# A change to a kernel

A Trainium2 kernel in raw Bass. Each change is traced through the code before it is run; then its result is given, and at the end why.

## The inputs

From the reference program:

~~~python
kernel_name = 'mk_decoder_postln_d4_seqx_r4_11e1e7'
~~~

The reference program's inputs, by name, type and shape:

~~~text
x: float32 [2, 1024, 256]
ctx_1024: float32 [2, 77, 256]
mask_S2_ik0: int32 [77]
mask_BxS2_bf0: bool [2, 77]
mask_Bx1xSxS2_ik1: int32 [2, 1, 1024, 77]
L0_attn_w_i: float32 [256]
L0_attn_w_f: float32 [256]
L0_attn_w_h: float32 [256]
L0_xattn_qkv_w: float32 [768, 256]
L0_xattn_proj_w: float32 [256, 256]
L0_xattn_proj_b: float32 [256]
L0_ffn_W_exp: float32 [256, 1024]
L0_ffn_b_exp: float32 [1024]
L0_ffn_up_weights: float32 [10, 512, 2, 2]
L0_ffn_up_bias: float32 [1024]
L0_ffn_down_weights: float32 [10, 512, 2, 2]
L0_ffn_W_con: float32 [1024, 256]
L0_ffn_b_con: float32 [256]
L0_ffn_down_bias: float32 [256]
L1_attn_Wq: float32 [256, 256]
L1_attn_bq: float32 [256]
L1_attn_Wk: float32 [256, 256]
L1_attn_bk: float32 [256]
L1_attn_Wv: float32 [256, 256]
L1_attn_bv: float32 [256]
L1_attn_Wo: float32 [256, 256]
L1_attn_bo: float32 [256]
L1_xattn_Wq: float32 [256, 256]
L1_xattn_Wk: float32 [256, 256]
L1_xattn_Wv: float32 [256, 256]
L1_xattn_Wo: float32 [256, 256]
L1_ffn_Wr: float32 [256, 8]
L1_ffn_Wg: float32 [8, 256, 512]
L1_ffn_Wu: float32 [8, 256, 512]
L1_ffn_Wd: float32 [8, 512, 256]
L1_ffn_Sg: float32 [256, 512]
L1_ffn_Su: float32 [256, 512]
L1_ffn_Sd: float32 [512, 256]
L2_attn_Wq: float32 [16, 16]
L2_attn_Wk: float32 [16, 16]
L2_attn_Wv: float32 [16, 16]
L2_attn_W_out: float32 [256, 256]
L2_attn_b_out: float32 [256]
L2_xattn_Wq: float32 [256, 64]
L2_xattn_bq: float32 [64]
L2_xattn_Wk: float32 [256, 64]
L2_xattn_bk: float32 [64]
L2_ffn_gate_W: float32 [256, 8]
L2_ffn_W1: float32 [8, 256, 128]
L2_ffn_b1: float32 [8, 128]
L2_ffn_W2: float32 [8, 128, 256]
L2_ffn_b2: float32 [8, 256]
L2_ffn_Ws1: float32 [256, 128]
L2_ffn_bs1: float32 [128]
L2_ffn_Ws2: float32 [128, 256]
L2_ffn_bs2: float32 [256]
L2_ffn_route_scale: float32 []
L3_attn_Wq: float32 [256, 256]
L3_attn_Wk: float32 [256, 256]
L3_attn_Wv: float32 [256, 256]
L3_attn_Wo: float32 [256, 256]
L3_xattn_Wq: float32 [256, 256]
L3_xattn_Wk: float32 [256, 256]
L3_xattn_Wv: float32 [256, 256]
L3_xattn_Wo: float32 [256, 256]
L3_ffn_router_w: float32 [256, 16]
L3_ffn_router_b: float32 [16]
L3_ffn_w1: float32 [16, 256, 512]
L3_ffn_b1: float32 [16, 512]
L3_ffn_w2: float32 [16, 512, 256]
L3_ffn_b2: float32 [16, 256]
~~~

## The kernel

This version passes the check below. Parts that the changes do not touch are left out, as marked.

~~~python
from contextlib import ExitStack
import concourse.bass as bass
from concourse import mybir
F32 = mybir.dt.float32
F32R = mybir.dt.float32r
BF16 = mybir.dt.bfloat16
I32 = mybir.dt.int32
U8 = mybir.dt.uint8
U32 = mybir.dt.uint32
ALU = mybir.AluOpType
ACT = mybir.ActivationFunctionType
AX = mybir.AxisListType
P = 128
D = 256
KT = D // P
NB = 2
S = 1024
T = NB * S
NT = T // P
CH = 512
NCH = T // CH
M = 77
H = 16
HD = D // H
HU = 4
NU = H // HU
# ... lines 27 to 152 left out
    def copy(eng, to, rows, h, which, rows_of, ready, cols=slice(0, S)):
# ... lines 154 to 167 left out
    def await_copies(eng, half):
        eng.wait_ge(keys_opened[half], copies)
        eng.wait_ge(queries_opened[half], copies)
# ... lines 171 to 200 left out
    def copy(eng, to, rows, h, which, ready, cols=slice(0, S)):
# ... lines 202 to 214 left out
    def await_copies(eng, half):
        if half == 0:
            eng.wait_ge(s.ones_set, 16)
        eng.wait_ge(keys_opened[half], 16 * HU)
        eng.wait_ge(queries_opened[half], 16 * HU)
# ... lines 220 to 222 left out
def row_norm(nc, env, products, rows=None, kept=True, ahead=None, masks=None, route=None, front=None):
    RING = 5 if route or front else 6
    TRING = 2
    LAG = 5
# ... lines 227 to 271 left out
            def turn(t):
                pe.wait_ge(s.normed, t + 1)
                if t >= TRING:
                    pe.wait_ge(s.stored, t - TRING + 1)
                for k in range(KT):
                    mm = pe.transpose(tr_ps[:, t % TRING, k * P:(k + 1) * P], env.x[:, t, k * P:(k + 1) * P], env.ident[:, :])
                mm.then_inc(s.spun, 1)
# ... lines 279 to 383 left out
NS = 10
FOLDS = ("up_low", "up_high", "down_high", "down_low")
def folding(nc, env, st, dram, fold):
    SUB = 32
# ... lines 388 to 394 left out
    spots = sbuf(nc, st, "spots", [P, 2, P // SUB])
# ... lines 396 to 453 left out
    def chain(eng, n):
        high, down = n in (1, 2), n // 2
        y, tmp = small[:, down], part[:, down]
        step, done = (s.d_step, s.down_spread) if down else (s.u_step, s.up_spread)
# ... lines 458 to 477 left out
        to = spread[:, n]
        if high:
            to = to.rearrange("p f (c i) -> p f c i", i=P // SUB)
            a = y.unsqueeze(3).broadcast_to([P, NB8, SUB, P // SUB])
            b = spots[:, 1, :].unsqueeze(1).unsqueeze(1).broadcast_to([P, NB8, SUB, P // SUB])
        else:
            to = to.rearrange("p f (a j) -> p f a j", j=SUB)
# ... lines 485 to 666 left out
def wide_cross(nc, env, dram, loaded):
# ... lines 668 to 673 left out
    with ExitStack() as st:
# ... lines 675 to 688 left out
        with ExitStack() as inner:
# ... lines 690 to 708 left out
            def _(pe):
                def scores(u):
                    if u >= 2:
                        pe.wait_ge(s.sub_done, u - 1)
                    b = u * QT // HT
                    for t in range(QT):
                        tok = (u * QT + t) * P
                        for k in range(KT):
                            mm = pe.matmul(score_ps[:, u % 2, t, 0:M], env.xT[:, k, tok:tok + P], qkT[:, k, b * M:(b + 1) * M],
                                           start=(k == 0), stop=(k == KT - 1), skip_group_check=True)
                    mm.then_inc(s.score_ready, 1)
                def turn(u):
                    pe.wait_ge(s.exp_done, u + 1)
                    if u >= 2:
                        pe.wait_ge(s.turned_kept, u - 1)
                    for t in range(QT):
                        mm = pe.transpose(turn_ps[0:M, u % 2, t, :], pr[:, u, t, :], env.ident[:, :])
                    mm.then_inc(s.turned, 1)
# ... lines 727 to 765 left out
            def _(act):
                def exponent(u):
                    act.wait_ge(s.sub_done, u + 1)
                    act.activation(pr[:, u], sc[:, u % 2], ACT.Exp, scale=scale).then_inc(s.exp_done, 1)
# ... lines 770 to 783 left out
            def _(dve):
                def soften(u):
# ... lines 786 to 788 left out
                    if u >= 2:
                        dve.wait_ge(s.exp_done, u - 1)
                    dve.tensor_tensor(sc[:, u % 2], score_ps[:, u % 2, :, 0:M], last(rowmax[:, u, :], M), ALU.subtract)                       .then_inc(s.sub_done, 1)
                def weigh(u):
                    dve.wait_ge(s.exp_done, u + 1)
                    dve.tensor_reduce(rowsum[:, u, :], pr[:, u], AX.X, ALU.add).then_inc(s.sum_done, 1)
                    dve.wait_ge(s.sum_done, u + 1)
                    dve.reciprocal(inv[:, u, :], rowsum[:, u, :]).then_inc(s.inv_done, 1)
# ... lines 797 to 821 left out
        def proj(pe, t, out, kept):
            b, half, j = t // J // 2, t // J % 2, t % J
            for k in range(KT):
                mm = pe.matmul(out, o[:, b * HT + KT * j + k, half * P:(half + 1) * P], projT[:, k, :], start=(k == 0), stop=False,
                               skip_group_check=True)
            return mm
        row_norm(nc, env, proj, rows=rows, kept=False)
# ... lines 829 to 911 left out
def steps_of(kind, half):
    lo, hi = half * CH, (half + 1) * CH
# ... lines 914 to 921 left out
def self_steps(kind):
# ... lines 923 to 925 left out
    else:
        packs = [(step,) for half in range(S // CH) for step in steps_of(kind, half)]
    return [[(j, lo, hi, sum(h - l for _, l, h in pack[:i])) for i, (j, lo, hi) in enumerate(pack)] for pack in packs]
def self_chunks(kind):
    if kind == "window":
        return [[(t, max(0, t * P - WIN), (t + 1) * P, t % 2 * WINQ) for t in (n, n + 1)] for n in range(0, S // P, 2)]
    out = []
    for half in range(S // CH):
        tiles = range(half * CH // P, (half + 1) * CH // P)
        ends = {t: S if kind == "full" else (t + 1) * P for t in tiles}
        some = [(t, k, min(k + CH, ends[t]), 0) for k in range(0, S, CH) for t in tiles if k < ends[t]]
        out += [[c] for c in sorted(some, key=lambda c: c[1] - c[2])]
    return out
def stacked_attention(nc, env, dram, kind, scale, w_count, front, ahead=None):
    TL = S // P
    HALVES = S // CH
    TH = TL // HALVES
    RING = 3
    SLOTS = 3
    PROBS = 3
    LAG = 2
    steps, chunks = self_steps(kind), self_chunks(kind)
    nS, nC = len(steps), len(chunks)
    units = [(b, u) for b in range(NB) for u in range(NU)]
    N = len(units)
    NS, NC = N * nS, N * nC
    LEAD = 10
    HP = 3 * HD
    COPIES = 3 * HU
    GROUPS = N // 2
    wq, wk, wv = env.w3[:, 0], env.w3[:, 1], env.w3[:, 2]
    biased = "bv" in dram
    half_of = [pack[0][1] // CH for pack in steps]
    opens = [i == 0 or half_of[i] != half_of[i - 1] for i in range(nS)]
    closes = [i == nS - 1 or half_of[i] != half_of[i + 1] for i in range(nS)]
    chunk_half = [chunk[0][0] // TH for chunk in chunks]
    NP = max(k0 // CH for chunk in chunks for _, k0, _, _ in chunk) + 1
    QUART = S // 4
    splits = [(what, k, x) for k in range(GROUPS) for what in ("keys", "queries") for x in range(4)]
    late = 2 if kind == "causal" else 0
    split_at = [nC // 2 + x for x in range(8 - late)]
    values_at = (3, 5, 6, 7) if kind == "causal" else (2, 3, 4, 5)
    def projections_due(c):
        g, i = divmod(c, nC)
        k = g // 2 + 1
        items = []
        if LEAD <= c < LEAD + 8:
            items.append(splits[8 + c - LEAD])
        if 1 < k < GROUPS and g % 2 == 0 and i in split_at:
            items.append(splits[8 * k + split_at.index(i)])
        if 1 < k < GROUPS and g % 2 and 1 <= i <= late:
            items.append(splits[8 * k + 7 - late + i])
        if i in values_at and g % 2 and k < GROUPS:
# ... lines 979 to 987 stand in the diff
        taken[by_dve] += 1
        holders.append((by_dve, taken[by_dve]))
# ... lines 990 to 1001 stand in the diff
    cleaned_by = [0]
    for step in range(NS):
        cleaned_by.append(cleaned_by[-1] + len(masked_sides(step)))
    with ExitStack() as st:
        wo = sbuf(nc, st, "wo", [P, KT, D])
        bo = sbuf(nc, st, "bo", [P, D]) if "bo" in dram else None
        o = sbuf(nc, st, "o", [P, KT, T])
        with ExitStack() as inner:
            parts, bias, bv = front.parts, front.bias, front.bv
            raw = sbuf(nc, inner, "raw", [P, 4, QUART])
            qst = sbuf(nc, inner, "qst", [P, SLOTS - 1, 2, S], F32R)
            kst = sbuf(nc, inner, "kst", [P, SLOTS - 1, 2, S], F32R)
            v = sbuf(nc, inner, "v", [P, 2, TL, H // 2, 2 * HD])
            prob = sbuf(nc, inner, "prob", [P, PROBS, HU, CH])
            cmax = sbuf(nc, inner, "cmax", [P, HU, TL, NP])
            negc = sbuf(nc, inner, "negc", [P, 2, HU, TH])
            crow = sbuf(nc, inner, "crow", [HU * TH, 2, P], F32R)
            byq = sbuf(nc, inner, "byq", [P, CH])
            pair = sbuf(nc, inner, "pair", [P, HALVES, CH])
            inv = sbuf(nc, inner, "inv", [P, CH // (2 * HD)])
            s = sems(nc, "q_cleared k_cleared split stacked0 stacked1 stacked2 wo_loaded ones_ready act_filled act_freed dve_filled dve_freed neg_ready c_loaded0 c_loaded1 s_ready exp_done "
                         "cleaned av_done turned inverted divided evacuated max_cleared")
            st_ps = psum(nc, inner, "st_ps", [P, 2, 2, CH])
            ring = psum(nc, inner, "ring", [P, RING, CH])
            acc = psum(nc, inner, "acc", [P, CH])
            block = inner.enter_context(nc.Block())
            c_loaded = (s.c_loaded0, s.c_loaded1)
            stacked = (s.stacked0, s.stacked1, s.stacked2)
            def stack_of(keys, g):
                slot = g % SLOTS
                return (kst if keys else qst)[:, slot - 1] if slot else front.first[:, 1 - keys]
            def stacks_done(g):
                return stacked[g % SLOTS], 16 * 2 * COPIES * (g // SLOTS + (g % SLOTS > 0))
            def closing(step):
                return 0 <= step < NS and closes[step % nS]
            def spot(key):
                return ring[:, entries[key][0] % RING, :]
            def filled(key):
                return entries[key][1] + 1
            def freed(e):
                by_dve, count = holders[e]
                return (s.dve_freed if by_dve else s.act_freed), count
# ... lines 1044 to 1046 left out
            def _(sp):
                def stack(g):
                    if g >= SLOTS:
                        sp.wait_ge(s.s_ready, 2 * nS * (g - SLOTS + 1))
# ... lines 1051 to 1063 left out
                for g in range(N):
                    if g + 1 < N:
                        stack(g + 1)
                    for half in range(HALVES):
                        n = g * HALVES + half
                        sp.wait_ge(*freed_of(("turn", n)))
                        for p in range(2):
                            sp.dma_start(stack_of(0, g)[HP:P:64, p, half * CH:(half + 1) * CH].bitcast(F32),
                                         crow[2 * TH * p:2 * TH * (p + 1), n % 2, :].bitcast(F32)).then_inc(c_loaded[half], 16)
                sp.wait_ge(s.wo_loaded, 16 * (1 + (bo is not None)))
            @block.gpsimd
            def _(pool):
                def divide(step):
# ... lines 1077 to 1079 left out
                    to = pair[:, half, :].rearrange("p (n r) -> p n r", r=2 * HD)[:, :, u % 2 * HD:(u % 2 + 1) * HD]
# ... lines 1081 to 1083 left out
                    pool.tensor_tensor(to, blocks[:, :, 0:HD], last(inv[:, :], HD), ALU.mult).then_inc(s.divided, 1)
                def split(item):
# ... lines 1086 to 1088 left out
                    hi, lo = (parts[:, which, part, x * QUART:(x + 1) * QUART] for part in range(2))
                    pool.wait_ge(*freed_of(item))
                    pool.tensor_tensor(lo, raw[:, n % 4, :], hi.bitcast(F32), ALU.subtract).then_inc(s.split, 1)
# ... lines 1092 to 1102 left out
                for c in range(LEAD):
                    splits_due(c)
                if bo is not None:
                    pool.wait_ge(s.wo_loaded, 32)
                for step in range(NS + LAG + 1):
                    if closing(step - LAG - 1):
                        divide(step - LAG - 1)
                    if step >= NS:
                        continue
                    for i, (sign, base, c0, c1) in enumerate(masked_sides(step)):
                        if i:
                            pool.wait_ge(s.cleaned, cleaned_by[step] + i)
                        else:
                            pool.wait_ge(s.exp_done, 2 * (step + 1))
                        to = prob[:, step % PROBS, :, c0:c1]
                        pool.affine_select(out=to, in_=to, compare_op=ALU.is_ge, fill=0.0, base=base,
                                           pattern=[[0, HU], [sign, c1 - c0]], channel_multiplier=-sign).then_inc(s.cleaned, 1)
                    if bo is not None and step % nS in (nS // 3, nS // 2):
                        t = 2 * (step // nS) + (step % nS == nS // 2)
                        pool.tensor_tensor(env.x[:, t, :], env.x[:, t, :], bo[:, :], ALU.add)
                    if step + LEAD < NC:
                        splits_due(step + LEAD)
            @block.tensor
            def _(pe):
                def room(key):
                    e = entries[key][0]
                    if e >= RING:
                        pe.wait_ge(*freed(e - RING))
                def project(what, k, x):
                    key = (what, k, x)
                    b, u = units[2 * k]
                    m, tok = u // 2, b * S + x * QUART
                    room(key)
                    w = wk if what == "keys" else wq
                    for kt in range(KT):
                        mm = pe.matmul(spot(key)[:, 0:QUART], w[:, kt, m * P:(m + 1) * P], env.xT[:, kt, tok:tok + QUART], start=(kt == 0),
                                       stop=(kt == KT - 1), skip_group_check=True)
                    mm.then_inc(s.act_filled, 1)
                def project_values(k, x):
                    key = ("values", k, x)
                    b, u = units[2 * k]
                    m = u // 2
                    room(key)
                    for i in range(2):
                        tok = b * S + (x * 2 + i) * P
                        for kt in range(KT):
# ... lines 1149 to 1246 stand in the diff
                    key = (what, k, x)
                    n = splits.index(key) - 8
                    which, m = int(what == "queries"), units[2 * k][1] // 2
                    act.wait_ge(s.act_filled, filled(key))
                    if k and x == 0:
                        if k == 1:
                            for half in range(HALVES):
                                front.await_copies(act, half)
                        else:
                            act.wait_ge(*stacks_done(2 * k - 2))
                        act.wait_ge(*stacks_done(2 * k - 1))
                    if n >= 4:
                        act.wait_ge(s.split, n - 3)
                    bias_of = bias[:, 1 - which, m:m + 1]
                    act.activation(parts[:, which, 0, x * QUART:(x + 1) * QUART], spot(key)[:, 0:QUART], ACT.Identity, bias=bias_of)
                    act.activation(raw[:, n % 4, :], spot(key)[:, 0:QUART], ACT.Identity, bias=bias_of).then_inc(s.act_freed, 1)
                def keep_values(k, x):
                    key = ("values", k, x)
                    act.wait_ge(s.act_filled, filled(key))
                    if k >= 2:
                        act.wait_ge(s.av_done, 2 * nS * (k - 1))
                    act.activation(v[:, k % 2, 2 * x:2 * x + 2, :, 0:HD], spot(key)[:, 0:D].rearrange("p (i h d) -> p i h d", i=2, h=H // 2),
                                   ACT.Copy).then_inc(s.act_freed, 1)
                def extras(c):
                    for what, g, x in projections_due(c):
                        if what != "values":
                            keep(what, g, x)
                        elif not biased:
                            keep_values(g, x)
                if not biased:
                    for x in range(4):
                        keep_values(0, x)
                for c in range(LEAD):
                    extras(c)
                for step in range(NS):
                    n = steps[step % nS][-1]
                    n = n[3] + n[2] - n[1]
                    for p in range(2):
                        if step >= PROBS:
                            act.wait_ge(s.av_done, step - PROBS + 1)
                        act.wait_ge(s.s_ready, 2 * step + p + 1)
                        act.activation(prob[:, step % PROBS, 2 * p:2 * p + 2, 0:n], st_ps[:, p, :, 0:n], ACT.Exp, scale=scale)\
                           .then_inc(s.exp_done, 1)
                    if step + LEAD < NC:
                        extras(step + LEAD)
            @block.vector
            def _(dve):
                def pieces(c, heads):
                    g, i = divmod(c, nC)
                    for a in heads:
                        key = ("piece", c, a)
                        dve.wait_ge(s.dve_filled, filled(key))
                        if g:
                            dve.wait_ge(s.neg_ready, (g - 1) * HALVES + chunk_half[i] + 1)
                        t, k0, k1, _ = chunks[i][0]
                        dve.tensor_reduce(cmax[:, a, t:t + 1, k0 // CH], spot(key)[:, 0:k1 - k0], AX.X, ALU.max)\
                           .then_inc(s.dve_freed, 1)
                def keep_values(k, x):
                    key = ("values", k, x)
                    m = units[2 * k][1] // 2
                    dve.wait_ge(s.dve_filled, filled(key))
                    if k >= 2:
                        dve.wait_ge(s.av_done, 2 * nS * (k - 1))
                    dve.tensor_tensor(v[:, k % 2, 2 * x:2 * x + 2, :, 0:HD], spot(key)[:, 0:D].rearrange("p (i h d) -> p i h d", i=2, h=H // 2),
                                      over(bv[:, m * P:(m + 1) * P], 2).rearrange("p i (h d) -> p i h d", h=H // 2), ALU.add)\
                       .then_inc(s.dve_freed, 1)
                def negate(c):
                    n = c // nC * HALVES + chunk_half[c % nC]
                    half = n % HALVES
# ... lines 1316 to 1333 stand in the diff
                    if hc:
                        dve.wait_ge(s.divided, hc)
                    dve.transpose(byq[:, :], acc[:, :]).then_inc(s.turned, 1)
                    dve.wait_ge(s.turned, hc + 1)
                    dve.reciprocal(inv[:, :], byq[:, :].rearrange("p (n r) -> p n r", r=2 * HD)[:, :, HD]).then_inc(s.inverted, 1)
                def put(step):
                    g, half = step // nS, half_of[step % nS]
                    b, u = units[g]
                    if u % 2:
                        dve.wait_ge(s.divided, g * HALVES + half + 1)
                        dve.transpose(o[:, u // 2, b * S + half * CH:b * S + (half + 1) * CH], pair[:, half, :]).then_inc(s.evacuated, 1)
                if biased:
                    dve.wait_ge(front.s.bv_loaded, 16)
                    for x in range(4):
# ... lines 1348 to 1367 stand in the diff
            return mm
        row_norm(nc, env, project, ahead=ahead)
def self_attention(nc, env, dram, kind, scale, w_count, front, ahead=None, masks=None):
    TL = S // P
    HALVES = S // CH
    TH = TL // HALVES
    RING = 3
    SLOTS = 3
    PROBS = 3
    LAG = 2
    steps, chunks = self_steps(kind), self_chunks(kind)
    nS, nC = len(steps), len(chunks)
    units = [(b, u) for b in range(NB) for u in range(NU)]
    N = len(units)
    NS, NC = N * nS, N * nC
    LEAD = nC
    wq, wk, wv = env.w3[:, 0], env.w3[:, 1], env.w3[:, 2]
    biased = "bv" in dram
    half_of = [pack[0][1] // CH for pack in steps]
    opens = [i == 0 or half_of[i] != half_of[i - 1] for i in range(nS)]
    closes = [i == nS - 1 or half_of[i] != half_of[i + 1] for i in range(nS)]
    chunk_half = [chunk[0][0] // TH for chunk in chunks]
    NP = max(k0 // CH for chunk in chunks for _, k0, _, _ in chunk) + 1 if kind != "window" else 1
    QUART = S // 4
    project_at = [nC // 2 + x // 2 * nC // 4 for x in range(8)]
    def part(k0):
        return k0 // CH if kind != "window" else 0
    def projections_due(c):
        g, i = divmod(c, nC)
        items = []
        for x in range(8):
            k = g // 2 + 1
            if k < N // 2 and g % 2 * nC + i == project_at[x]:
                items.append(("keys" if x < 4 else "queries", k, x % 4))
            if g == 2 and i == x * nC // 8 or c == nC // 2 - 1 and x >= 4:
                items.append(("values", g // 2, x))
        return items
    def turns_due(c):
        spots = [c - 1] * (c > 0) + [c] * (c == NC - 1)
        return [i // nC * HALVES + chunk_half[i % nC] for i in spots
                if i % nC == nC - 1 or chunk_half[i % nC] != chunk_half[i % nC + 1]]
    entries, holders, taken = {}, [], [0, 0]
    def enter(key, by_dve):
        entries[key] = (len(holders), taken[by_dve])
        taken[by_dve] += 1
        holders.append((by_dve, taken[by_dve]))
    for x in range(4):
        enter(("values", 0, x), int(biased))
    for c in range(NC):
        for a in (2, 3, 0, 1):
            enter(("piece", c, a), 1)
# ... lines 1419 to 1422 left out
    def masked_sides(step):
        sides = []
        for j, lo, hi, at in steps[step % nS] if kind != "full" else ():
            off, n = lo - j * P, hi - lo
            if off < P:
                sides.append((1, off, at, at + min(n, P - off)))
            if kind == "window" and off + n > WIN:
                skip = max(0, WIN - off)
                sides.append((-1, WIN - 1 - off - skip, at + skip, at + n))
        return sides
    cleaned_by = [0]
    for step in range(NS):
        cleaned_by.append(cleaned_by[-1] + len(masked_sides(step)))
    with ExitStack() as st:
# ... lines 1437 to 1439 left out
        with ExitStack() as inner:
# ... lines 1441 to 1444 left out
            prob = sbuf(nc, inner, "prob", [P, PROBS, HU, CH])
            cmax = sbuf(nc, inner, "cmax", [P, HU, TL, NP])
            negc = sbuf(nc, inner, "negc", [P, 2, HU, TH])
            crow = sbuf(nc, inner, "crow", [HU * TH, 2, P])
            byq = sbuf(nc, inner, "byq", [P, CH])
            pair = sbuf(nc, inner, "pair", [P, HALVES, CH])
            inv = sbuf(nc, inner, "inv", [P, CH // (2 * HD)])
            seen = sbuf(nc, inner, "seen", [P, 2, 2 * WINQ])
            s = sems(nc, "wo_loaded bv_loaded ones_ready act_filled act_freed dve_filled dve_freed neg_ready c_loaded0 c_loaded1 s_ready exp_done seen_max "
# ... lines 1454 to 1456 left out
            acc = psum(nc, inner, "acc", [P, CH])
            block = inner.enter_context(nc.Block())
            c_loaded = (s.c_loaded0, s.c_loaded1)
# ... lines 1460 to 1464 left out
            def stacks_done(g):
                return stacked[g % SLOTS], 16 * 2 * HU * (g // SLOTS + (g % SLOTS > 0))
            def closing(step):
                return 0 <= step < NS and closes[step % nS]
            def spot(key):
                return ring[:, entries[key][0] % RING, :]
            def filled(key):
                return entries[key][1] + 1
# ... lines 1473 to 1478 left out
            def _(sp):
                def stack(g):
                    if g < SLOTS:
                        sp.wait_ge(cleared[g], 2)
                    else:
                        sp.wait_ge(s.s_ready, 2 * nS * (g - SLOTS + 1))
# ... lines 1485 to 1500 left out
                for n in range(N * HALVES):
                    g, half = divmod(n, HALVES)
                    sp.wait_ge(*freed_of(("turn", n)))
                    sp.dma_start(heads_of(0, g)[HD:P:2 * HD, half * CH:(half + 1) * CH], crow[:, n % 2, :]).then_inc(c_loaded[half], 16)
                    if half and g + 2 < N:
                        stack(g + 2)
                sp.wait_ge(s.wo_loaded, 16 * (1 + (bo is not None)))
            @block.gpsimd
            def _(pool):
                def divide(step):
# ... lines 1511 to 1513 left out
                    to = pair[:, half, :].rearrange("p (n r) -> p n r", r=2 * HD)[:, :, u % 2 * HD:(u % 2 + 1) * HD]
# ... lines 1515 to 1517 left out
                    pool.tensor_tensor(to, blocks[:, :, 0:HD], last(inv[:, :], HD), ALU.mult).then_inc(s.divided, 1)
# ... lines 1519 to 1527 left out
                for step in range(NS + LAG + 1):
# ... lines 1529 to 1532 left out
                    for i, (sign, base, c0, c1) in enumerate(masked_sides(step)):
                        if i:
                            pool.wait_ge(s.cleaned, cleaned_by[step] + i)
                        else:
                            pool.wait_ge(s.exp_done, 2 * (step + 1))
                        to = prob[:, step % PROBS, :, c0:c1]
                        pool.affine_select(out=to, in_=to, compare_op=ALU.is_ge, fill=0.0, base=base,
                                           pattern=[[0, HU], [sign, c1 - c0]], channel_multiplier=-sign).then_inc(s.cleaned, 1)
# ... lines 1541 to 1544 left out
            def _(pe):
                def room(key):
                    e = entries[key][0]
                    if e >= RING:
                        pe.wait_ge(*freed(e - RING))
# ... lines 1550 to 1559 left out
                def project_values(b, x):
# ... lines 1561 to 1563 left out
                    for k in range(KT):
                        mm = pe.matmul(spot(key)[:, 0:D], env.xT[:, k, tok:tok + P], wv[:, k, :], start=(k == 0), stop=(k == KT - 1),
                                       skip_group_check=True)
                    mm.then_inc(s.dve_filled if biased else s.act_filled, 1)
                def group(step, p, c):
                    pack = steps[step % nS] if step is not None else []
                    chunk = chunks[c % nC] if c is not None else []
                    if pack:
                        g = step // nS
                        if step:
                            pe.wait_ge(s.exp_done, 2 * (step - 1) + p + 1)
                        if p == 0 and opens[step % nS]:
                            pe.wait_ge(c_loaded[half_of[step % nS]], 16 * (g + 1))
                    if chunk:
                        gm = c // nC
                        if p == 0 and c in (0, nC // 2):
                            front.await_copies(pe, c * 2 // nC)
                        elif p == 0 and c % nC == 0:
                            pe.wait_ge(*stacks_done(gm))
                            if gm == 1:
                                pe.wait_ge(s.ones_set, 16 * (SLOTS - 1))
                        masked = kind == "window" and p == 0 or kind == "causal" and chunk[0][2] == (chunk[0][0] + 1) * P
                    for i in range(max(len(pack), len(chunk))):
                        if i < len(pack):
                            j, lo, hi, at = pack[i]
                            for side in range(2):
# ... lines 1590 to 1593 left out
                                if i == len(pack) - 1 and side:
                                    mm.then_inc(s.s_ready, 1)
                        if i < len(chunk):
                            t, k0, k1, at = chunk[i]
                            for side in range(2):
# ... lines 1599 to 1605 left out
                                if i == len(chunk) - 1 and not masked:
                                    mm.then_inc(s.dve_filled, 1)
                    for side in range(2 if chunk and masked else 0):
                        to = spot(("piece", c, 2 * (1 - p) + side))
                        if kind == "causal":
                            n = chunk[0][2] - chunk[0][1]
                            mm = pe.matmul(to[:, n - P:n], env.identb[:, :], env.causal_qk[:, :], start=False, stop=True,
                                           skip_group_check=True)
# ... lines 1614 to 1616 left out
                        else:
                            pe.matmul(to[:, 0:P], env.identb[:, :], env.window_qk[:, WIN:], start=False, stop=True, skip_group_check=True)
                            mm = pe.matmul(to[:, WINQ:2 * WINQ], env.identb[:, :], env.window_qk[:, :], start=False, stop=True,
                                           skip_group_check=True)
                        mm.then_inc(s.dve_filled, 1)
                def extras(c):
                    for n in turns_due(c):
                        key = ("turn", n)
                        room(key)
                        pe.wait_ge(s.neg_ready, n + 1)
                        pe.transpose(spot(key)[0:HU * TH, 0:P], negc[:, n % 2].rearrange("p a t -> p (a t)"), env.ident[:, :])\
                          .then_inc(s.dve_filled, 1)
                    for what, g, x in projections_due(c):
                        if what == "values":
                            project_values(g, x)
                        else:
                            project(what, g, x)
                def weigh(step):
                    g, i = divmod(step, nS)
                    b, u = units[g]
                    half = half_of[i]
                    hc = g * HALVES + half
                    if masked_sides(step):
                        pe.wait_ge(s.cleaned, cleaned_by[step + 1])
                    else:
                        pe.wait_ge(s.exp_done, 2 * (step + 1))
                    if opens[i]:
                        pe.wait_ge(*freed_of(("values", b, 7 if kind == "full" or half else 3)))
                        if hc:
                            pe.wait_ge(s.turned, hc)
                    for n, (j, lo, hi, at) in enumerate(steps[i]):
                        for a in range(HU):
                            mm = pe.matmul(acc[32 * a:32 * (a + 1), lo - half * CH:hi - half * CH],
                                           v[:, b, j, u * HU + a, :], prob[:, step % PROBS, a, at:at + hi - lo],
                                           start=(opens[i] and n == 0), stop=closes[i], skip_group_check=True)
                    mm.then_inc(s.av_done, 1)
# ... lines 1653 to 1671 left out
            def _(act):
                def keep(what, k, x):
                    key = (what, k, x)
                    act.wait_ge(s.act_filled, filled(key))
                    if what == "keys" and x == 0:
                        if k == 1:
                            for half in range(HALVES):
                                front.await_copies(act, half)
# ... lines 1680 to 1689 left out
                def extras(c):
                    for what, g, x in projections_due(c):
                        if what != "values":
                            keep(what, g, x)
                        elif not biased:
                            keep_values(g, x)
# ... lines 1696 to 1712 left out
            def _(dve):
                def pieces(c, heads):
                    g, i = divmod(c, nC)
                    for a in heads:
                        key = ("piece", c, a)
                        dve.wait_ge(s.dve_filled, filled(key))
                        if g:
                            dve.wait_ge(s.neg_ready, (g - 1) * HALVES + chunk_half[i] + 1)
                        (t, k0, k1, _), final = chunks[i][0], chunks[i][-1]
                        if len(chunks[i]) == 2 and t:
                            dve.tensor_reduce(cmax[:, a, t:t + 2, 0], spot(key)[:, 0:2 * WINQ].rearrange("p (t n) -> p t n", t=2),
                                              AX.X, ALU.max).then_inc(s.dve_freed, 1)
                        else:
                            if len(chunks[i]) == 2:
                                dve.tensor_reduce(cmax[:, a, 1:2, 0], spot(key)[:, WINQ:2 * WINQ], AX.X, ALU.max)
                            dve.tensor_reduce(cmax[:, a, t:t + 1, part(k0)], spot(key)[:, 0:k1 - k0], AX.X, ALU.max)\
                               .then_inc(s.dve_freed, 1)
# ... lines 1730 to 1756 left out
                def negate(c):
                    n = c // nC * HALVES + chunk_half[c % nC]
                    half = n % HALVES
                    dve.wait_ge(s.seen_max, 2 * (c + 1))
                    dve.tensor_reduce(negc[:, n % 2], cmax[:, :, half * TH:(half + 1) * TH, :], AX.X, ALU.max, negate=True)\
                       .then_inc(s.neg_ready, 1)
                def extras(c):
                    if c % nC == nC - 1 or chunk_half[c % nC] != chunk_half[c % nC + 1]:
                        negate(c)
                    for n in turns_due(c):
                        key = ("turn", n)
                        dve.wait_ge(s.dve_filled, filled(key))
                        if n >= 2:
                            dve.wait_ge(c_loaded[n % 2], 16 * (n // 2))
                        dve.tensor_copy(crow[:, n % 2, :], spot(key)[0:HU * TH, 0:P]).then_inc(s.dve_freed, 1)
                    for what, b, x in projections_due(c):
                        if what == "values" and biased:
                            keep_values(b, x)
# ... lines 1775 to 1811 left out
        row_norm(nc, env, project, ahead=ahead, masks=masks)
def cross_attention(nc, env, dram, kind, hd, scale, weights, w_count, mask=None, ahead=None, route=None, split=None, early=None):
    G = HD // hd
    NX = H // G // HU
    VW = 2 * HD
    TL = S // P
    PER = TL + 1
    LEAD = 2
    HALVES = S // CH
    units = [(b, u) for b in range(NB) for u in range(NX)]
    N = len(units)
# ... lines 1823 to 1836 left out
    with ExitStack() as st:
        wo = sbuf(nc, st, "wo", [P, KT, D]) if G == 1 else None
        o = sbuf(nc, st, "o", [P, KT, T])
        with ExitStack() as inner:
# ... lines 1841 to 1845 left out
            prob = sbuf(nc, inner, "prob", [M, 2, HU, CH])
            negc = sbuf(nc, inner, "negc", [P, 2, HU, TL])
            crow = sbuf(nc, inner, "crow", [HU * TL, P])
            byq = sbuf(nc, inner, "byq", [P, CH])
            pair = sbuf(nc, inner, "pair", [P, HALVES, CH])
# ... lines 1851 to 1858 left out
            acc = psum(nc, inner, "acc", [P, CH])
# ... lines 1860 to 1898 left out
            def _(pe):
# ... lines 1900 to 1924 left out
                def piece(g, t):
# ... lines 1926 to 1934 left out
                    masked = kind != "xcausal" or t == 0
# ... lines 1936 to 1942 left out
                def turn(g):
                    e = g * PER + TL
                    pe.wait_ge(s.max_done, e)
                    pe.transpose(max_ps[0:HU * TL, e % 2, 0:P], negc[:, g % 2].rearrange("p a t -> p (a t)"), env.ident[:, :])\
                      .then_inc(s.max_ready, 1)
# ... lines 1948 to 1968 left out
                def weigh(g, h, gg):
                    b, u = units[g]
                    n = (g * HALVES + h) * G + gg
                    pe.wait_ge(s.exp_done, 2 * (g * HALVES + h + 1))
                    if n:
                        pe.wait_ge(s.turned, n)
                    for a in range(HU):
                        mm = pe.matmul(acc[32 * a:32 * a + VW, :], v[:, b, (u * HU + a) * G + gg, :],
                                       prob[:, (g * HALVES + h) % 2, a, :], start=True, stop=True, skip_group_check=True)
                    mm.then_inc(s.av_done, 1)
# ... lines 1979 to 2057 left out
                def turn(g):
                    e = g * PER + TL
                    dve.wait_ge(s.max_ready, e + 1)
                    if g:
                        dve.wait_ge(s.c_loaded, 16 * HU * g)
                    dve.tensor_copy(crow[:, :], max_ps[0:HU * TL, e % 2, 0:P]).then_inc(s.max_done, 1)
# ... lines 2064 to 2116 left out
def expert_split(nc, st, dram, NG, per, F):
    NWE = KT * per * F + per * F // P * D
    hi = sbuf(nc, st, "w_hi", [P, NG, NWE], F32R)
    lo = sbuf(nc, st, "w_lo", [P, NG, NWE], F32R)
# ... lines 2121 to 2137 left out
    return named(hi=hi, lo=lo, NG=NG, per=per, F=F, opened=staticmethod(opened))
# ... lines 2139 to 2334 left out
        front = opening()
        row_norm(nc, env, turned(env, lambda k, t: y[:, k, t * P:(t + 1) * P]), ahead=ahead, front=front)
    return front
def routed_moe(nc, env, dram, E, K, F, glu, shared, out=None, ahead=None, front=None, early=None):
# ... lines 2339 to 2344 left out
    NWE = NW * KT * F + NF * D
# ... lines 2346 to 2351 left out
    PAIR = 2
    NU2 = NT // PAIR
    RU = 8 if glu else 6
# ... lines 2355 to 2361 left out
    spot = {item: n for n, item in enumerate(order)}
# ... lines 2363 to 2411 left out
        room = sbuf(nc, st, "room", [P, RU * PAIR * K * D])
# ... lines 2413 to 2436 left out
        rows, ys = env.rows_dram, env.ys_dram
# ... lines 2438 to 2656 left out
            def turn(j):
                act_e.wait_ge(s.t_ready, j + 1)
                if j >= 2:
                    act_e.wait_ge(s.up_ready, j - 1)
                act_e.activation(xbT[:, j % 2].rearrange("p k n -> p (k n)"), B[:, j % 2, 0:D], ACT.Copy).then_inc(s.t_kept, 1)
# ... lines 2662 to 2863 left out
    def group(prefix):
        return {n[len(prefix):]: a for n, a in d.items() if n.startswith(prefix)}
# ... lines 2866 to 2868 left out
        env = named(
            w_ready=nc.alloc_semaphore("w_ready"), wide=sbuf(nc, st, "wide", [P, d["L1x_W"].shape[1]]), pad_dram=d["pad_mask"],
            pad_qk=sbuf(nc, st, "pad_qk", [P, NB, M], BF16), pad_kq=sbuf(nc, st, "pad_kq", [M, NB, 1]), sel16=sbuf(nc, st, "sel16", [P, HU]), sel8=sbuf(nc, st, "sel8", [P, HU]),
            rows_dram=d["rows_dram"], ys_dram=d["ys_dram"],
            xT=sbuf(nc, st, "xT", [P, KT, T]), x=sbuf(nc, st, "x", [P, NT, D]), ctxT=sbuf(nc, st, "ctxT", [P, KT, NB * M]),
            ident=sbuf(nc, st, "ident", [P, P]), identb=sbuf(nc, st, "identb", [P, P], BF16),
# ... lines 2875 to 2878 left out
        env.w3 = env.wide[:, 0:3 * KT * D].rearrange("p (a k n) -> p a k n", a=3, k=KT)
        env.logits = env.wide[:, 3 * KT * D:3 * KT * D + NT * 16]
# ... lines 2881 to 3021 left out
        rows = 2 * HU * hd
# ... lines 3023 to 3050 left out
    for n, m, sm, rows in (("W1", "W1", "Ws1", False), ("W2", "W2", "Ws2", True)):
# ... lines 3052 to 3078 left out
~~~

## The check

Each version is built for the chip and then run in the instruction-level simulator with its race detector on. The run must end, and the outputs must be finite and agree with the reference within bounds. A version can fail by a data race, a semaphore race, a deadlock, NaN or inf, wrong values, a read of memory that it has not written, or a refusal by the build. The simulator fills memory that was never written with NaN and refuses most reads of bytes that still belong to an earlier tile.

## Change 1, to the kernel above

~~~diff
--- before.py
+++ after.py
@@ -979,9 +979,9 @@
             items.append(("values", (g + 1) // 2, values_at.index(i)))
         return items
     def turns_due(c):
-        spots = [c - 1] * (c > 0) + [c] * (c == NC - 1)
-        return [i // nC * HALVES + chunk_half[i % nC] for i in spots
-                if i % nC == nC - 1 or chunk_half[i % nC] != chunk_half[i % nC + 1]]
+        i = c - 1
+        ends = c and (i % nC == nC - 1 or chunk_half[i % nC] != chunk_half[i % nC + 1])
+        return [i // nC * HALVES + chunk_half[i % nC]] if ends else []
     entries, holders, taken = {}, [], [0, 0]
     def enter(key, by_dve):
         entries[key] = (len(holders), taken[by_dve])
@@ -990,12 +990,15 @@
     for x in range(4):
         enter(("values", 0, x), int(biased))
     for c in range(NC):
-        for a in (2, 3, 0, 1):
+        for a in (2, 3):
             enter(("piece", c, a), 1)
         for n in turns_due(c):
             enter(("turn", n), 1)
         for item in projections_due(c):
             enter(item, int(item[0] == "values" and biased))
+        for a in (0, 1):
+            enter(("piece", c, a), 1)
+    enter(("turn", N * HALVES - 1), 1)
     def masked_sides(step):
         j, lo, hi, _ = steps[step % nS][0]
         return [(1, 0, 0, P)] if kind == "causal" and lo == j * P else []
@@ -1149,98 +1152,93 @@
                             mm = pe.matmul(spot(key)[:, i * P:(i + 1) * P], env.xT[:, kt, tok:tok + P], wv[:, kt, m * P:(m + 1) * P],
                                            start=(i == 0 and kt == 0), stop=(kt == KT - 1), skip_group_check=True)
                     mm.then_inc(s.dve_filled if biased else s.act_filled, 1)
-                def group(step, p, c):
-                    pack = steps[step % nS] if step is not None else []
-                    chunk = chunks[c % nC] if c is not None else []
-                    if pack:
-                        g = step // nS
-                        if step:
-                            pe.wait_ge(s.exp_done, 2 * (step - 1) + p + 1)
-                        if p == 0 and opens[step % nS]:
-                            pe.wait_ge(c_loaded[half_of[step % nS]], 32 * (g + 1))
-                    if chunk:
-                        gm = c // nC
-                        if p == 0 and c in (0, TH):
-                            front.await_copies(pe, c // TH)
-                        elif p == 0 and c % nC == 0:
-                            pe.wait_ge(*stacks_done(gm))
-                        t, k0, k1, _ = chunk[0]
-                        masked = kind == "causal" and k1 == (t + 1) * P
-                    for side in range(2 if pack else 0):
-                        j, lo, hi, _ = pack[0]
+                def scores(step, p):
+                    g = step // nS
+                    if step:
+                        pe.wait_ge(s.exp_done, 2 * (step - 1) + p + 1)
+                    if p == 0 and opens[step % nS]:
+                        pe.wait_ge(c_loaded[half_of[step % nS]], 32 * (g + 1))
+                    j, lo, hi, _ = steps[step % nS][0]
+                    for side in range(2):
                         rows = slice(64 * side, 64 * (side + 1))
                         mm = pe.matmul(st_ps[:, p, side, 0:hi - lo], stack_of(1, g)[rows, p, j * P:(j + 1) * P], stack_of(0, g)[rows, p, lo:hi],
                                        start=True, stop=True, skip_group_check=True)
-                        if side:
-                            mm.then_inc(s.s_ready, 1)
-                    for side in range(2 if chunk else 0):
-                        key = ("piece", c, 2 * (1 - p) + side)
+                    mm.then_inc(s.s_ready, 1)
+                def pieces(c, pair):
+                    gm = c // nC
+                    if pair == 1 and c in (0, TH):
+                        front.await_copies(pe, c // TH)
+                    elif pair == 1 and c % nC == 0:
+                        pe.wait_ge(*stacks_done(gm))
+                    t, k0, k1, _ = chunks[c % nC][0]
+                    masked = kind == "causal" and k1 == (t + 1) * P
+                    for side in range(2):
+                        key = ("piece", c, 2 * pair + side)
                         room(key)
                         rows = slice(64 * side, 64 * side + HP)
-                        mm = pe.matmul(spot(key)[:, 0:k1 - k0], stack_of(0, gm)[rows, 1 - p, t * P:(t + 1) * P],
-                                       stack_of(1, gm)[rows, 1 - p, k0:k1], start=True, stop=(not masked), skip_group_check=True)
+                        mm = pe.matmul(spot(key)[:, 0:k1 - k0], stack_of(0, gm)[rows, pair, t * P:(t + 1) * P],
+                                       stack_of(1, gm)[rows, pair, k0:k1], start=True, stop=(not masked), skip_group_check=True)
                         if not masked:
                             mm.then_inc(s.dve_filled, 1)
-                    for side in range(2 if chunk and masked else 0):
-                        to = spot(("piece", c, 2 * (1 - p) + side))
+                    for side in range(2 if masked else 0):
+                        to = spot(("piece", c, 2 * pair + side))
                         pe.matmul(to[:, k1 - k0 - P:k1 - k0], env.identb[:, :], env.causal_qk[:, :], start=False, stop=True,
                                   skip_group_check=True).then_inc(s.dve_filled, 1)
+                def turn(n):
+                    key = ("turn", n)
+                    room(key)
+                    pe.wait_ge(s.neg_ready, n + 1)
+                    pe.transpose(spot(key)[0:HU * TH, 0:P], negc[:, n % 2].rearrange("p a t -> p (a t)"), env.ident[:, :])\
+                      .then_inc(s.dve_filled, 1)
                 def extras(c):
                     for n in turns_due(c):
-                        key = ("turn", n)
-                        room(key)
-                        pe.wait_ge(s.neg_ready, n + 1)
-                        pe.transpose(spot(key)[0:HU * TH, 0:P], negc[:, n % 2].rearrange("p a t -> p (a t)"), env.ident[:, :])\
-                          .then_inc(s.dve_filled, 1)
+                        turn(n)
                     for what, g, x in projections_due(c):
                         if what == "values":
                             project_values(g, x)
                         else:
                             project(what, g, x)
-                def weigh(step, later):
+                def weigh(step):
                     g, i = divmod(step, nS)
                     half = half_of[i]
                     hc = g * HALVES + half
                     j, lo, hi, _ = steps[i][0]
-                    n = hi - lo
-                    mid = n // 2 if n == CH else n
-                    c0, c1 = (mid, n) if later else (0, mid)
-                    if not later:
-                        if masked_sides(step):
-                            pe.wait_ge(s.cleaned, cleaned_by[step + 1])
-                        else:
-                            pe.wait_ge(s.exp_done, 2 * (step + 1))
-                    if opens[i] and not later:
+                    if masked_sides(step):
+                        pe.wait_ge(s.cleaned, cleaned_by[step + 1])
+                    else:
+                        pe.wait_ge(s.exp_done, 2 * (step + 1))
+                    if opens[i]:
                         pe.wait_ge(*freed_of(("values", g // 2, 3 if kind == "full" or half else 1)))
                         if hc:
                             pe.wait_ge(s.turned, hc)
-                    for a in range(HU if c1 > c0 else 0):
-                        mm = pe.matmul(acc[32 * a:32 * (a + 1), lo - half * CH + c0:lo - half * CH + c1],
-                                       v[:, g // 2 % 2, j, units[g][1] % 2 * HU + a, :], prob[:, step % PROBS, a, c0:c1],
-                                       start=(opens[i] and not later), stop=closes[i], skip_group_check=True)
-                        if a == HU - 1 and c1 == n:
-                            mm.then_inc(s.av_done, 1)
+                    for a in range(HU):
+                        mm = pe.matmul(acc[32 * a:32 * (a + 1), lo - half * CH:hi - half * CH],
+                                       v[:, g // 2 % 2, j, units[g][1] % 2 * HU + a, :], prob[:, step % PROBS, a, 0:hi - lo],
+                                       start=opens[i], stop=closes[i], skip_group_check=True)
+                    mm.then_inc(s.av_done, 1)
                 pe.wait_ge(env.w_ready, w_count)
                 for x in range(4):
                     project_values(0, x)
                 for c in range(LEAD):
-                    for p in range(2):
-                        group(None, p, c)
+                    pieces(c, 1)
                     extras(c)
+                    pieces(c, 0)
                 pe.wait_ge(s.ones_ready, 2)
                 for step in range(NS):
-                    c = step + LEAD if step + LEAD < NC else None
-                    group(step, 0, c)
+                    c = step + LEAD
+                    scores(step, 0)
+                    if c < NC:
+                        pieces(c, 1)
                     if step >= LAG:
-                        weigh(step - LAG, False)
-                    group(step, 1, c)
-                    if step >= LAG:
-                        weigh(step - LAG, True)
-                    if c is not None:
+                        weigh(step - LAG)
+                    if c < NC:
                         extras(c)
+                        pieces(c, 0)
+                    scores(step, 1)
+                    if c == NC - 1:
+                        turn(N * HALVES - 1)
                 for step in range(NS - LAG, NS):
-                    weigh(step, False)
-                    weigh(step, True)
+                    weigh(step)
             @block.scalar
             def _(act):
                 def keep(what, k, x):
@@ -1316,18 +1314,22 @@
                     dve.wait_ge(*freed_of(("piece", c, 1)))
                     dve.tensor_reduce(negc[:, n % 2], cmax[:, :, half * TH:(half + 1) * TH, :], AX.X, ALU.max, negate=True)\
                        .then_inc(s.neg_ready, 1)
+                def turn(n):
+                    key = ("turn", n)
+                    dve.wait_ge(s.dve_filled, filled(key))
+                    if n >= 2:
+                        dve.wait_ge(c_loaded[n % 2], 32 * (n // 2))
+                    dve.tensor_copy(crow[:, n % 2, :], spot(key)[0:HU * TH, 0:P]).then_inc(s.dve_freed, 1)
                 def extras(c):
-                    if c % nC == nC - 1 or chunk_half[c % nC] != chunk_half[c % nC + 1]:
-                        negate(c)
                     for n in turns_due(c):
-                        key = ("turn", n)
-                        dve.wait_ge(s.dve_filled, filled(key))
-                        if n >= 2:
-                            dve.wait_ge(c_loaded[n % 2], 32 * (n // 2))
-                        dve.tensor_copy(crow[:, n % 2, :], spot(key)[0:HU * TH, 0:P]).then_inc(s.dve_freed, 1)
+                        turn(n)
                     for what, b, x in projections_due(c):
                         if what == "values" and biased:
                             keep_values(b, x)
+                def closing_pieces(c):
+                    pieces(c, (0, 1))
+                    if c % nC == nC - 1 or chunk_half[c % nC] != chunk_half[c % nC + 1]:
+                        negate(c)
                 def turned(step):
                     hc = step // nS * HALVES + half_of[step % nS]
                     dve.wait_ge(s.av_done, step + 1)
@@ -1348,20 +1350,22 @@
                         keep_values(0, x)
                 dve.wait_ge(s.max_cleared, 1)
                 for c in range(LEAD):
-                    pieces(c, (2, 3, 0, 1))
+                    pieces(c, (2, 3))
                     extras(c)
+                    closing_pieces(c)
                 for step in range(NS + LAG + 3):
                     c = step + LEAD if step + LEAD < NC else None
                     if c is not None:
                         pieces(c, (2, 3))
+                        extras(c)
                     if closing(step - LAG - 2):
                         put(step - LAG - 2)
                     if closing(step - LAG):
                         turned(step - LAG)
                     if c is not None:
-                        pieces(c, (0, 1))
-                    if c is not None:
-                        extras(c)
+                        closing_pieces(c)
+                    if c == NC - 1:
+                        turn(N * HALVES - 1)
         def project(pe, t, out, kept):
             for g in range(KT):
                 mm = pe.matmul(out, o[:, g, t * P:(t + 1) * P], wo[:, g, :], start=(g == 0), stop=(g == KT - 1), skip_group_check=True)
~~~

### Trace

1. Hunks in order.
 - `turns_due`: returns only the turn for chunk c-1; the last turn is no longer listed at c = NC-1.
 - `enter` loop: ring entry order becomes pieces 2,3, then turns, then projections, then pieces 0,1, per c, with turn N*HALVES-1 entered at the very end. It touches `entries`, `holders` and the 3-bank `ring`.
 - PE: `group` is split into `scores` and `pieces`, with a new `turn`. `weigh` is no longer cut in two. The main loop order becomes scores 0, pieces pair 1, weigh, extras, pieces pair 0, scores 1, last turn. It touches `s_ready`, `dve_filled`, `act_filled`, `av_done`, `st_ps` and `acc`.
 - - DVE: `turn` and `closing_pieces` are added; `negate` moves from `extras` into `closing_pieces`, and so stays behind pieces 0,1.
 - DVE loop: extras run between pieces (2,3) and pieces (0,1); the last turn runs at the end.
 - The ACT and Pool programs are not changed.

2. Do the entries match the issue orders? PE per c issues `pieces(c, 1)` (keys 2,3), `extras(c)` (turn, then projections), `pieces(c, 0)` (keys 0,1). That equals the entry order, in the lead-in and in the main loop. DVE per c takes pieces (2,3), turn, biased values, pieces (0,1), the same order among its own entries, so `filled` counts and `dve_freed` counts line up. The last turn is entered after c = NC-1 and issued on both engines after that c's pieces 0,1. At c = NC-1, `turns_due` looks at chunk NC-2, which is in the same half as NC-1, so no turn is doubled. Order matches.

3. Does a turn wait for a negate that comes later? PE `turn(n)` waits `s.neg_ready, n + 1`. DVE raises it in `closing_pieces(c-1)`, before `extras(c)`. For the last one, `closing_pieces(NC-1)` precedes `turn(N * HALVES - 1)`. The `crow` reuse still has `c_loaded[n % 2], 32 * (n // 2)`. Closed by these orders.

4. Are the score inputs ready in time? Causal: `self_chunks` gives half 0 four chunks (tiles 0 to 3) and half 1 eight, so nC = 12; LEAD is 10. Turn of half 1 of unit g is due at c = 12(g+1), step 12g+2. The lines of `steps_of` are partly left out; a causal half 0 holding key tiles 0 to 3 would make half 1 open at i = 4, later than 2. For full, nC = 16 and the turn falls at step 16g+6, ahead of i = 8. The last turn, at step NC-1-LEAD, is one step earlier than such a place. Nothing found there.

5. Does the merged `weigh` keep its semantics? `start=opens[i]` now covers the whole column range in one matmul per a, each a on its own 32-partition quadrant, `acc[32 * a:32 * (a + 1)...]`. The PSUM page of the Trainium skill says the first matmul's flag clears the bits of the bank on the quadrants written only, so the four do not disturb each other. `av_done` goes up once per step, as before, on the last matmul. The waits on `cleaned` or `exp_done`, on values and on `turned` are kept. Sound.

6. Ring of three: which entry does each `room` wait for, and who frees it? `room` waits `freed(e - RING)`, RING = 3.
 - No extras: p2, p3, p0, p1. p1 waits for p2 of the same c, freed by DVE, which does not need ACT.
 - One ACT projection Q: p2, p3, Q, p0, p1. p0 waits for p2, p1 for p3. Next c's p2 waits for Q, by which time `scores(step, 1)` has been issued. Fine.
 - Turn and Q: p2, p3, T, Q, p0, p1. p0 waits for p3 and p1 for T, freed by DVE. Fine.
 - Two projections Q, V: p2, p3, Q, V, p0, p1. p1 waits for Q, which ACT frees. This needs a closer look.

7. When does ACT free Q of chunk c? Its loop runs, for both p, `act.wait_ge(s.s_ready, 2 * step + p + 1)` and the exponent, and only then `extras(step + LEAD)`, where `keep` does `.then_inc(s.act_freed, 1)`. So Q of chunk c needs the exponent of p = 1 at step c-LEAD, which needs `s_ready` at 2*step+2. That increment comes from `scores(step, 1)`, which PE now issues after `pieces(c, 0)`. If p1 must wait for Q, the wait is circular. Before the change the pair-0 pieces stood ahead of Q in the ring, and extras followed both score groups.

8. Does any c with c ≥ LEAD have two projections? Take causal: N = 2*4 = 8 units, GROUPS = 4, `values_at = (3, 5, 6, 7)`.
 - `LEAD <= c < LEAD + 8` gives one split at each of c = 10 to 17.
 - Values come for odd g at i = 3, 5, 6, 7. For g = 1 these are c = 15, 17, 18, 19.
 - At c = 15: `splits[8 + 5]` = ("queries", 1, 1), and ("values", 1, 0), in that order. c = 17 has the same overlap with `splits[15]`.

9. Trip at c = 15, step 5, with e as the entry of p2. `turns_due(15)` looks at i = 2: no turn. Entries: p2 e, p3 e+1, queries e+2, values e+3, p0 e+4, p1 e+5.
 - PE: `scores(5, 0)` raises `s_ready` to 11. Pieces 2,3 and `weigh(3)` go out. queries waits for e-1 (p1 of c = 14) and values for e (p2), both DVE. p0 waits for e+1 (p3), DVE.
 - p1 waits for e+2, queries, held by ACT.
 - ACT: the exponent of step 5, p = 0 runs at `s_ready` 11. For p = 1 it waits for 12, and so never reaches `extras(15)`.
 - PE stands in `room(("piece", 15, 1))`, and `scores(5, 1)`, which would give 12, lies behind it in PE's queue. DVE cannot help: it does not increment `act_freed`.
 Biased or not, the result is the same, since queries always belongs to ACT.

10. Would another kind escape? Full has nC = 16: splits at c = 10 to 17 are g = 0, i = 10 to 15 and g = 1, i = 0, 1; values sit at i = 2 to 5 of odd g; later splits are at even g. There is no double, and with a turn case 6 holds. So the cycle depends on a causal layer going through `stacked_attention`. The calling line is left out; the kernel is a decoder, and this function carries its own causal settings (`late`, `values_at`, `causal_qk`).

11. Weighing: entry order, turns, weigh and stack waits close. The ring slot wait of piece 1 at c = 15 against ACT's extras is certain on every schedule for the causal kind, and nothing else was found to come earlier. The forecast is a deadlock at step 5 of the first causal layer, with the chance of passing resting on the unseen kind.

Verdict before the run: it deadlocks (chance of passing: 8 in 100).

### Result

The version deadlocked.

~~~text
DeadlockException: Deadlock detected!
simulate(): machine quiescent with 36 timeline(s) still parked — deadlock:
  core 0 I-2723: parked on SemWait { wait: SyncWait { sync_type: semaphore, id: 140, ant_name: Some("split_249"), wait_mode: sem_ge_imm, wait_value: Some(8), wait_reg: None }, receive_overhead_ns: 0 }
  core 0 I-2964: parked on SemWait { wait: SyncWait { sync_type: semaphore, id: 147, ant_name: Some("act_freed_256"), wait_mode: sem_ge_imm, wait_value: Some(6), wait_reg: None }, receive_overhead_ns: 35 }
  core 0 I-3462: parked on SemWait { wait: SyncWait { sync_type: semaphore, id: 147, ant_name: Some("act_freed_256"), wait_mode: sem_ge_imm, wait_value: Some(6), wait_reg: None }, receive_overhead_ns: 29 }
[cut]
~~~

## Trying a fix

Step 9 found it. The two waits for `act_freed_256` at 6 fit PE's `room` and Pool's `split`, both on ("queries", 1, 1), ACT's sixth entry if values are biased; `split_249` at 8 is likely SP's next stack. The rest is cut. `scores(step, 1)` must precede `pieces(c, 0)`.

~~~diff
--- before.py
+++ after.py
@@ -1234,6 +1234,7 @@
                     if c < NC:
                         extras(c)
+                    scores(step, 1)
+                    if c < NC:
                         pieces(c, 0)
-                    scores(step, 1)
                     if c == NC - 1:
                         turn(N * HALVES - 1)
~~~

`s_ready` reaches 12 before piece 1 of chunk 15 asks for the queries slot, so ACT can finish its exponent and free it. `scores(step, 1)` waits only for the exponent of the step before. Ring entries keep their order, every step still issues both scores, and the last turn still follows pieces 0 and 1. The left-out stack waits and a fault hidden behind step 5 are the remaining risks. Chance of passing: 90 in 100.

The patched version passed the check.

The run confirms that the swap removes the cycle, in the simulator only, as the patched version was not run on a chip. It cures the fault and keeps `extras` between the piece pairs, but pieces 0 and 1 now queue behind `scores(step, 1)` and its wait for the previous exponent. The try's "must precede" is too strong: ACT calling `extras` between its two exponents would also break the cycle.

## Why change 1 failed

An engine may wait for a slot only if its holder can free it without an increment that stands later in the waiting engine's queue. The kernel before the change kept this: `extras` followed both score groups. The rule comes from the code's own queue order and waits; the Trainium skill's page on debugging hangs lists unsatisfiable waits as a cause, so a chip would hang too (not run).

The trace in hindsight. The forecast was right. Steps 6 to 9 decided it, and the patched version, which moves only `scores(step, 1)` ahead of `pieces(c, 0)`, bears them out. Step 10 rested on the left-out call for the causal kind, and step 4 partly on left-out `steps_of`. The result supports the first: the awaited count of ACT's frees equals the count for `splits[13]` when ACT keeps no values, so the run was likely causal and biased. Step 9 had left the bias open.

To carry over. When pieces and projections of a shared ring are reordered, or an increment that a slot's holder depends on moves in the waiting engine's queue, recompute for each entry which engine frees the slot RING entries back, at the chunks that owe the most extras. Then check that this engine can free it without an increment the waiting engine issues later in its own queue.
